# A change to a kernel

A Trainium2 kernel in Tile. Each change is traced through the code before it is run; then its result is given, and at the end why.

## The inputs

From the reference program:

~~~python
kernel_name = 'mk_gnn_ffn_d1_gnn_r16_d39c63'
~~~

The reference program's inputs, by name, type and shape:

~~~text
x: float32 [6250, 256]
src: int32 [100000]
dst: int32 [100000]
L0_gnn_W: float32 [256, 256]
L0_gnn_att_src: float32 [8, 32]
L0_gnn_att_dst: float32 [8, 32]
L0_gnn_bias: float32 [256]
L0_gnn_W_res: float32 [256, 256]
L0_gnn_ln1_g: float32 [256]
L0_gnn_ln1_b: float32 [256]
L0_gnn_ln2_g: float32 [256]
L0_gnn_ln2_b: float32 [256]
L0_gnn_ffn_w1: float32 [256, 1024]
L0_gnn_ffn_b1: float32 [1024]
L0_gnn_ffn_w2: float32 [1024, 256]
L0_gnn_ffn_b2: float32 [256]
L0_ffn_Wr: float32 [256, 8]
L0_ffn_br: float32 [8]
L0_ffn_ln_g: float32 [8, 256]
L0_ffn_ln_b: float32 [8, 256]
L0_ffn_W1: float32 [8, 256, 1024]
L0_ffn_b1: float32 [8, 1024]
L0_ffn_W2: float32 [8, 1024, 256]
L0_ffn_b2: float32 [8, 256]
~~~

## The kernel

This version passes the check below. Parts that the changes do not touch are left out, as marked.

~~~python
from contextlib import ExitStack, nullcontext
import concourse.bass as bass
import concourse.tile as tile
from concourse import mybir
from concourse._compat import with_exitstack
from concourse.masks import make_identity
F32 = mybir.dt.float32
BF16 = mybir.dt.bfloat16
I32 = mybir.dt.int32
U32 = mybir.dt.uint32
AF = mybir.ActivationFunctionType
ALU = mybir.AluOpType
# ... lines 13 to 15 left out
P = 128
# ... lines 17 to 20 left out
G = 4
W32 = 32
BIG = float(1 << 20)
ROOM = {"PE": 7.5, "DVE": 7.6, "ACT": 5.0, "POOL": 2.6, "SP": 1e9}
EDGES = {"PE": 1.3, "DVE": 2.0}
BEHIND = {"PE": 0.5, "DVE": 1.4}
ROOM_AFTER = {"PE": 3.9, "DVE": 3.5, "ACT": 3.5, "POOL": 2.6, "SP": 1e9}
QUEUE = 40.0
def other_path(tc, env):
    nc = tc.nc
    (NT, NP, H, HD, D, DA, DT, ET, NE) = (env[k] for k in
                                          ("NT", "NP", "H", "HD", "D", "DA", "DT", "ET", "NE"))
# ... lines 33 to 36 left out
        env[k] for k in ("acc_lo", "acc_hi", "KHI", "abp", "srct", "dstt", "ident", "pcol", "jrow",
                         "zeros"))
    with ExitStack() as octx:
        op = octx.enter_context(tc.tile_pool(name="op", bufs=1))
        ops = octx.enter_context(tc.tile_pool(name="ops", bufs=1, space=PSUM))
        before = op.tile([P, P], F32, name="before")
# ... lines 43 to 64 left out
            same = op.tile([P, P], F32, name="same")
# ... lines 66 to 116 left out
        nc.sync.dma_start(accd[NP:, :], zeros[:, :DA])
        with tc.For_i(0, NT) as t:
            hb = op.tile([P, DT], F32, name="hb")
            nc.sync.dma_start(hb, tab_s[bass.ds(t * P, P), :])
            ab = op.tile([P, DA], F32, name="ab")
# ... lines 122 to 126 left out
        with tc.For_i(0, ET) as i:
# ... lines 128 to 130 left out
            ge = op.tile([P, 2 * H], F32, name="ge")
            gather(gh, tab_s, ci[:, 0:1])
            gather(ga, tab_a, ci[:, 0:1])
            gather(ge, tab_e, ci[:, 1:2])
            nc.vector.tensor_add(ga, ga, ge[:, :H])
            nc.vector.scalar_tensor_tensor(ga, ga, SLOPE, ga, op0=ALU.mult, op1=ALU.max)
            nc.vector.tensor_sub(ga, ga, ge[:, H:])
            msg = op.tile([P, DA], F32, name="omsg")
# ... lines 139 to 142 left out
            po = ops.tile([P, DA], F32, name="po")
            nc.tensor.matmul(po, same, msg, start=True, stop=True)
            so = op.tile([P, DA], F32, name="so")
# ... lines 146 to 153 left out
def gnn_moe_kernel(
    ctx: ExitStack,
# ... lines 156 to 181 left out
):
    nc = tc.nc
    N, D = x.shape
    H, HD = att_src.shape
    NE = src.shape[0]
    F = ffn_w1.shape[1]
    E = Wr.shape[1]
    KD = D // P
    KF = F // P
    NT = -(-N // P)
    NP = NT * P
    LAST = N - (NT - 1) * P
    DA = D + H
# ... lines 195 to 199 left out
    while EP < ET:
# ... lines 201 to 207 left out
        groups.append((EP, m))
        EP += G * m
    NQ = len(groups)
    NW = NQ * G
    runs = []
    for q, (t0, m) in enumerate(groups):
        if not runs or runs[-1][1] != m:
            runs.append([q, m, t0, 0, 0])
# ... lines 216 to 221 left out
    BT = 256
    BJ = BT // P
    NB = (2 * N + E * (BT - 1)) // BT
    NS = min(NB, -(-(2 * N + E * BT // 2) // BT))
    NF = min(NS, -(-2 * N // BT) + 1)
    AHEAD = 3
    NX = NB + NS - NF + AHEAD
    turn_of = list(range(NF - (NS - NF)))
    for i in range(NS - NF):
        turn_of += [NF - (NS - NF) + i, NF + i]
    turn_of += range(NS, NX)
# ... lines 233 to 239 left out
    GHI = min([q for q in range(NQ) if groups[q][0] * P >= edge], default=NQ)
# ... lines 241 to 248 left out
    cp = ctx.enter_context(tc.tile_pool(name="const", bufs=1))
    dp = ctx.enter_context(tc.tile_pool(name="dram", bufs=1, space=DRAM))
    rp = ctx.enter_context(tc.tile_pool(name="route", bufs=1))
    gnn = ctx.enter_context(ExitStack())
    gp = gnn.enter_context(tc.tile_pool(name="gnn", bufs=1))
# ... lines 254 to 264 left out
    accd = dp.tile([NP + P, DA], F32, name="accd")
    acc_lo = gp.tile([P, KHI + 2, DA], F32, name="acc_lo")
    hi_pool = ctx.enter_context(ExitStack())
    acc_hi = hi_pool.enter_context(tc.tile_pool(name="hi", bufs=1, side="right")).tile(
        [P, NT + 1 - KHI, DA], F32, name="acc_hi")
# ... lines 270 to 275 left out
    gdp = gnn.enter_context(tc.tile_pool(name="gdp", bufs=2))
    before = gnn.enter_context(ExitStack())
    op_ = before.enter_context(tc.tile_pool(name="before", bufs=1, side="right"))
# ... lines 279 to 286 left out
    PR_B1, PR_G, PR_B = 0, E * KF, E * KF + E * KD
    PR_FB1 = PR_B + E * KD
    PR_L1G, PR_L1B = PR_FB1 + KF, PR_FB1 + KF + KD
# ... lines 290 to 311 left out
    after = cp.tile([P, P], F32, name="after")
# ... lines 313 to 327 left out
    pe = cp.tile([P, E, KF + 2 * KD], F32, name="pe")
# ... lines 329 to 333 left out
    def first_group(t):
        share = min(1.0, (t * P / N) ** 0.5)
        e = NE * share - 5.0 * (NE * share * (1.0 - share)) ** 0.5
        return max([q for q in range(NQ) if groups[q][0] * P <= e], default=0)
# ... lines 338 to 393 left out
    with ExitStack() as actx:
        ap_ = actx.enter_context(tc.tile_pool(name="a1", bufs=1, side="right"))
        aw = actx.enter_context(tc.tile_pool(name="aw", bufs=3, side="right"))
        aps = actx.enter_context(tc.tile_pool(name="aps", bufs=2, space=PSUM))
        ap1 = actx.enter_context(tc.tile_pool(name="ap1", bufs=1, space=PSUM))
# ... lines 399 to 446 left out
        for r0, w, c0 in ((PR_B1, KF, 0), (PR_G, KD, KF), (PR_B, KD, KF + KD)):
# ... lines 448 to 483 left out
        for i0, (t0, t1) in enumerate(sets):
# ... lines 485 to 498 left out
            xt = aw.tile([P, G, KD, P], F32, name="xt", bufs=2)
            for j in range(n):
# ... lines 501 to 511 left out
                for k in range(KD):
                    nc.scalar.activation(xt[:, j, k, :], tp[:, k, :], AF.Identity,
# ... lines 514 to 516 left out
                for k in range(KD):
                    nc.tensor.matmul(ph, xt[:, j, k, :], wc[:, k, :], start=k == 0,
# ... lines 519 to 530 left out
            nc.sync.dma_start(xt_d[t0:t1].rearrange("t p c -> p t c"),
                              xt[:, :n].rearrange("p t k c -> p t (k c)"))
# ... lines 533 to 560 left out
        red = ap_.tile([P, 1], F32, name="red")
        nc.vector.tensor_sub(tmp[:, :, 1:], drf[:, :, 1:], drf[:, :, :P - 1])
        nc.vector.memset(tmp[:, :, 0:1], 0.0)
        nc.vector.tensor_reduce(red, tmp.rearrange("p c e -> p (c e)"), axis=AX.X, op=ALU.min)
        nc.vector.tensor_scalar(bad[:, 2:3], red, 0.0, None, op0=ALU.is_lt)
# ... lines 566 to 607 left out
        first = wb[:, :NW].rearrange("p (q j) -> p q j", j=G)
        gi = ap_.tile([P, NQ], I32, name="gi")
        kff = ap_.tile([P, NQ], F32, name="kff")
        nc.vector.tensor_copy(gi, first[:, :, 0])
# ... lines 612 to 621 left out
        nc.vector.tensor_scalar(kff, kff, float(P), None, op0=ALU.mult)
        sn = ap_.tile([P, NQ], F32, name="sn")
        for j in range(G):
            q = slice(j * W32, (j + 1) * W32)
            nc.vector.tensor_scalar(sn[q], first[q, :, j], pcol[q], float(-j * W32), op0=ALU.add,
# ... lines 627 to 630 left out
        nc.vector.tensor_sub(sn, first[:, :, 0], kff)
# ... lines 632 to 639 left out
        nc.vector.scalar_tensor_tensor(limit, first[:, :, 0], P - 0.5, limit, op0=ALU.add,
                                       op1=ALU.min)
        wl = ap_.tile([P, NW], F32, name="wl")
        nc.vector.scalar_tensor_tensor(
            wl.rearrange("p (q j) -> p q j", j=G), first, W32 - 0.5,
# ... lines 645 to 654 left out
        nc.vector.tensor_reduce(red, real, axis=AX.X, op=ALU.max)
        nc.vector.tensor_scalar(bad[:, 3:4], red, 0.0, None, op0=ALU.is_gt)
        nc.vector.tensor_sub(real[:, 1:], endt[:, 0, 1:], endt[:, 1, :EP - 1])
        nc.vector.memset(real[:, 0:1], 0.0)
        nc.vector.tensor_reduce(red, real, axis=AX.X, op=ALU.min)
        nc.vector.tensor_scalar(bad[:, 4:5], red, 0.0, None, op0=ALU.is_lt)
        badr = ap_.tile([P, 1], F32, name="badr")
        nc.vector.tensor_reduce(badr, bad, axis=AX.X, op=ALU.max)
        pc = ap1.tile([P, 1], F32, name="pb")
        nc.tensor.matmul(pc, ones, badr, start=True, stop=True)
        good = ap_.tile([P, 1], F32, name="good")
        nc.vector.tensor_scalar(good, pc, 0.5, None, op0=ALU.is_lt)
        nc.vector.tensor_scalar(other, pc, 0.5, None, op0=ALU.is_gt)
        stmp = lrf.rearrange("p c e -> p (c e)")[:, :EP]
        nc.vector.tensor_scalar(stmp, srct, float(DUMMY), good, op0=ALU.subtract, op1=ALU.mult)
        nc.vector.tensor_scalar(srce, stmp, float(DUMMY), None, op0=ALU.add)
        for c in range(NCW - 1, max(CHI, NCW - 2) - 1, -1):
            fetch_nodes(c, ap_, 2)
        split_rows(ap_)
    with tc.If(nc.values_load(other[0:1, 0:1], min_val=0, max_val=1) > 0):
        other_path(tc, locals())
    before.close()
    gw = gnn.enter_context(tc.tile_pool(name="gw", bufs=1))
    w1_sb = gw.tile([P, KD, F], F32, name="w1_sb")
    w2_sb = gw.tile([P, KF, D], F32, name="w2_sb")
# ... lines 680 to 688 stand in the diff
    edges = gnn.enter_context(ExitStack())
    bg = edges.enter_context(tc.tile_pool(name="bg", bufs=4))
    bw = edges.enter_context(tc.tile_pool(name="bw", bufs=2))
    bps = edges.enter_context(tc.tile_pool(name="bps", bufs=1, space=PSUM))
    right = ctx.enter_context(ExitStack())
    live = {}
    def step_tiles(s, a):
        q, i = order[s]
        t0, m = groups[q]
        return a[:, t0:t0 + G * m].rearrange("p (j m) -> p j m", m=m)[:, :, i]
    def fetch(s):
        gs = bg.tile([P, G, DT], F32, name="gs")
        q, i = order[s]
        t0, m = groups[q]
        for j in range(G):
            t = t0 + j * m + i
            nc.gpsimd.indirect_dma_start(
                out=gs[:, j, :], out_offset=None, in_=tab_s,
                in_offset=bass.IndirectOffsetOnAxis(ap=srce[:, t:t + 1], axis=0))
        live[s, "gs"] = gs
    def spread(s):
        q, i = order[s]
        oh = bw.tile([P, G, W32], F32, name="oh", bufs=6)
# ... lines 712 to 715 left out
        if i == 0:
            qd = bw.tile([P, G, 2 * H], F32, name="qd", bufs=3)
# ... lines 718 to 721 left out
    def turn_spread(s):
        po = cps.tile([P, KD, 2 * P], F32, name="pt", bufs=2)
        nc.tensor.transpose(po[:, 0, :P], live[s, "oh"].rearrange("p j r -> p (j r)"), ident)
        oht = bw.tile([P, P], F32, name="oht")
        nc.scalar.activation(oht, po[:, 0, :P], AF.Copy)
        live[s, "oht"] = oht
    def give(s):
# ... lines 729 to 731 left out
        fac = bw.tile([P, G * 2 * H], F32, name="fac")
        nc.scalar.activation(fac, pz, AF.Copy)
        live[s, "pz"] = fac
    def weigh(s):
        gs = live.pop((s, "gs"))
        ww = bw.tile([P, G, 2 * H], F32, name="ww")
        nc.vector.tensor_tensor(ww, gs[:, :, D:],
                                live.pop((s, "pz")).rearrange("p (j c) -> p j c", j=G), op=ALU.mult)
        msg = bw.tile([P, G, DA], F32, name="msg")
# ... lines 741 to 746 left out
    def add_tiles(s):
        q, i = order[s]
        last = i == groups[q][1] - 1
        oh, msg = live.pop((s, "oh")), live.pop((s, "msg"))
        if i == 0:
            live[q, "pl"] = bps.tile([P, DA], F32, name="pl")
        pl = live[q, "pl"]
        for j in range(G):
            nc.tensor.matmul(pl[j * W32:(j + 1) * W32, :], oh[:, j, :], msg[:, j, :],
                             start=i == 0, stop=last)
        if last:
            part = bw.tile([P, DA], F32, name="part")
            nc.scalar.activation(part, pl, AF.Copy)
            live[q, "part"] = part
    def behind_group(f):
        def g(s):
            q, i = order[s]
            if i == groups[q][1] - 1:
                f(q)
        return g
    @behind_group
    def place(q):
        oh2 = bw.tile([P, P], F32, name="oh2")
        nc.vector.tensor_scalar(oh2, jrow[:, :P], snloc[:, q:q + 1], None, op0=ALU.is_equal)
        live[q, "oh2"] = oh2
    @behind_group
    def add_nodes(q):
# ... lines 774 to 780 stand in the diff
    @behind_group
    def sum_up(q):
        half = acc_hi if q >= GHI else acc_lo
        k = nc.vector.value_load(kfi[0:1, q:q + 1], min_val=0, max_val=half.shape[1] - 2)
        to = half[:, bass.ds(k, 2), :]
        nc.vector.tensor_add(to, to, live.pop((q, "p2")))
    STAGES = ((sum_up, 6), (weigh, 3), (give, 2), (add_tiles, 4), (place, 4), (turn_spread, 1),
              (spread, 0), (add_nodes, 5), (fetch, 0))
    LASTST = 6
    class Task:
        def __init__(self, fn, eng, cost, deps=(), take=None, free=None):
            self.fn, self.eng, self.cost, self.take, self.free = fn, eng, cost, take, free
            self.deps = []
            for d in deps:
                d, gap = d if isinstance(d, tuple) else (d, None)
                if gap is None:
                    gap = 0 if d.eng == eng == "DVE" else 1
                self.deps.append((d, gap))
            self.step = None
    pending, urgent = [], []
    held = []
    def task(*a, **k):
        t = Task(*a, **k)
        if urgent:
            pending.insert(urgent[0], t)
            urgent[0] += 1
        else:
            pending.append(t)
        return t
    def run_tasks(s, room):
        more = True
        while more:
            more = False
            for t in list(pending):
                if ((t.take and held.count(t.take) == 2) or room[t.eng] <= 0.0
                        or any(d.step is None or d.step + gap > s for d, gap in t.deps)):
                    continue
                pending.remove(t)
                t.step = s
                room[t.eng] -= t.cost
                if t.take:
                    held.append(t.take)
                if t.free:
                    held.remove(t.free)
                t.fn()
                more = True
    def back(tasks, n):
        return tasks[-n:][:1] if len(tasks) >= n else []
    def turn(src, to, env, scale=None):
        n = env["n"]
        pt = cps.tile([P, KD, 2 * P], F32, name="pt", bufs=2)
        for j in range(n):
            for k in range(KD):
                nc.tensor.transpose(pt[:, k, j * P:(j + 1) * P], src[:, j, k * P:(k + 1) * P],
                                    ident)
        xt = cw.tile([P, KD, 2 * P], F32, name=f"turned_{to}")
        if scale is None:
            nc.scalar.activation(xt[:, :, :n * P], pt[:, :, :n * P], AF.Copy)
        else:
            for k in range(KD):
                nc.scalar.activation(xt[:, k, :n * P], pt[:, k, :n * P], AF.Identity,
                                     bias=scale[:, KD + k:KD + k + 1], scale=scale[:, k:k + 1])
        env[to] = xt
    def up(c, env, w1, func, b):
        W = env["n"] * P
        if c % 2 == 0:
            env["ph"] = cps.tile([P, 2, 2 * P], F32, name="ph", bufs=2)
        ph = env["ph"]
        for k in range(KD):
# ... lines 850 to 856 stand in the diff
        if j == 0 and c0 == 0:
            env["py"] = cps.tile([P, 2, D], F32, name="py", bufs=2)
        if c0 == 0 and "row" in env:
            nc.tensor.matmul(env["py"][:, j, :], one3, env["row"], start=True, stop=False)
        for c in range(c0, c1):
            nc.tensor.matmul(env["py"][:, j, :], env["ht", c][:, j * P:(j + 1) * P], w2[:, c, :],
                             start=c == 0 and "row" not in env, stop=c == KF - 1)
    turns, downs_, ups_ = [], [], []
    waiting = []
    def net(env, src, deps, w1, w2, func, b, more=(), scale=None, more2=()):
        n = env["n"]
        tn = task(lambda: turn(src(), "in", env, scale and scale()), "PE", 0.3 * n,
                  [*deps, *[(d, 0) for d in back(ups_, 2)]])
        free = [(d, 0) for d in back(downs_, 2)]
        ups = [task(lambda c=c: up(c, env, w1(), func, b()), "PE", 0.46 * n, [tn, *more, *free])
               for c in range(KF)]
        dn = []
        for j in range(n):
            for c in range(0, KF, 2):
                dn.append(task(lambda j=j, c=c: down(j, c, c + 2, env, w2()), "PE", 0.92,
                               [(dn[-1], 0)] if dn else [ups[-1], *more2],
                               take=None if dn else "py"))
        if not urgent:
            before = [t for t in waiting if t.step is None]
            for t in before:
                pending.remove(t)
            every = KF // len(before) if before else 1
            for i, t in enumerate(before):
                pending.insert(pending.index(ups[min((i + 1) * every, KF) - 1]) + 1, t)
            waiting[:] = dn
        turns.append(tn)
        ups_.append(ups[-1])
        downs_.append(dn[-1])
        return dn[-1]
    mv3 = rp.tile([P, NT, 2], F32, name="mv3")
    top = rp.tile([P, NT, 8], F32, name="top")
    topi = rp.tile([P, NT, 8], U32, name="topi")
    slots = [rp.tile([P, NT], I32, name=f"slot{k}") for k in range(2)]
    xes = {}
    def load_nodes(t0, n, env):
        xin = cw.tile([P, 2, D], F32, name="xin", bufs=3)
        res = cw.tile([P, 2, D], F32, name="res")
        full = min(t0 + n, NT - 1) if LAST < P else t0 + n
        if full < t0 + n:
            nc.vector.memset(xin[:, n - 1, :], 0.0)
        if full > t0:
            nc.sync.dma_start(xin[:, :full - t0, :],
                              x[t0 * P:full * P, :].rearrange("(t p) d -> p t d", p=P))
        if full < t0 + n:
            nc.sync.dma_start(xin[:LAST, n - 1, :], x[(NT - 1) * P:N, :])
        nc.sync.dma_start(res[:, :n],
                          res_d[t0 * P:(t0 + n) * P, :].rearrange("(t p) d -> p t d", p=P))
        env["xin"], env["res"] = xin, res
    def divide(t0, n, env):
        a = acc_lo[:, t0:t0 + n, :] if t0 <= KHI else acc_hi[:, t0 - KHI:t0 - KHI + n, :]
        if t0 == KHI:
            nc.vector.tensor_tensor(a, a, acc_hi[:, 0:n, :], op=ALU.add)
        rd = cw.tile([P, 2, H], F32, name="rd")
        nc.vector.reciprocal(rd[:, :n], a[:, :, D:])
        av_ = a[:, :, :D].rearrange("p t (h d) -> p t h d", h=H)
        nc.vector.tensor_tensor(av_, av_, rd[:, :n, :, None].to_broadcast([P, n, H, HD]),
                                op=ALU.mult)
        res = env["res"]
        nc.vector.tensor_add(res[:, :n], res[:, :n], a[:, :, :D])
    def norm_out(n, env):
        o = env["res"]
        mv = cw.tile([P, 2, 2], F32, name="mvc")
        r = cw.tile([P, 2], F32, name="rc")
        for j in range(n):
            bn(cw, mv[:, j, :], o[:, j, :])
        rstd(cw, r[:, :n], mv[:, :n, 1], EPS)
        nm = cw.tile([P, 2], F32, name="nm")
        nc.vector.scalar_tensor_tensor(nm[:, :n], mv[:, :n, 0], -1.0, r[:, :n], op0=ALU.mult,
                                       op1=ALU.mult)
        env["nm"], env["r"] = nm, r
    def norm_rows(n, env):
        for j in range(n):
            oj = env["res"][:, j, :]
# ... lines 935 to 942 stand in the diff
        xn = env["xin"]
        nc.vector.tensor_add(xn[:, :n], xn[:, :n], env["py"][:, :n])
    def norm_new(t0, n, env):
        for j in range(n):
            bn(cw, mv3[:, t0 + j, :], env["xin"][:, j, :])
        v = mv3[:, t0:t0 + n, 1]
        rr = cw.tile([P, 2], F32, name="rr", bufs=4)
        nb = cw.tile([P, 2], F32, name="nb", bufs=4)
        vv = cw.tile([P, 4], F32, name="vv", bufs=4)
        rs = cw.tile([P, 4], F32, name="rs", bufs=4)
        for i, e in enumerate((EPS2, EPS)):
            nc.vector.tensor_scalar(vv[:, i * n:(i + 1) * n], v, e, None, op0=ALU.add)
        rsqrt(cw, rs[:, :2 * n], vv[:, :2 * n])
        nc.vector.tensor_mul(rr[:, :n], rs[:, :n], rs[:, n:2 * n])
        nc.vector.tensor_mul(rr[:, :n], rr[:, :n], vv[:, :n])
        nc.vector.scalar_tensor_tensor(nb[:, :n], mv3[:, t0:t0 + n, 0], -1.0, rs[:, :n],
                                       op0=ALU.mult, op1=ALU.mult)
        env["rr"], env["nb"], env["rs"] = rr, nb, rs
    def store_new(t0, n, env):
        for j in range(n):
# ... lines 963 to 966 left out
    def place_of(u):
        return units[u + 1][1] if u % 2 == 0 and u + 1 < len(units) else 0
    def make_normed(n, env, u):
        if u % 2 == 0:
            xes[u // 2] = cw.tile([P, 4, DX], F32, name="xe")
        xe = xes[u // 2][:, place_of(u):place_of(u) + 2, :D]
        for j in range(n):
            nc.scalar.activation(xe[:, j, :], env["xin"][:, j, :], AF.Identity,
                                 bias=env["nb"][:, j:j + 1], scale=env["rs"][:, j:j + 1])
        env["xe"] = xe
    def logits(n, env):
        pl = cps.tile([P, 2, 2 * P], F32, name="ph", bufs=2)[:, 0, :]
        for j in range(n):
            for k in range(KD):
                nc.tensor.matmul(pl[:, j * E:(j + 1) * E], env["rt"][:, k, j * P:(j + 1) * P],
                                 wr_sb[:, k, :], start=k == 0, stop=k == KD - 1)
        lt = cw.tile([P, 2 * E], F32, name="lt")
        nc.scalar.activation(lt[:, :n * E], pl[:, :n * E], AF.Copy)
        env["pl"] = lt
    def choose(t0, n, env):
        for j in range(n):
            lg = cw.tile([P, E], F32, name="lg")
            nc.vector.scalar_tensor_tensor(lg, env["pl"][:, j * E:(j + 1) * E],
                                           env["rr"][:, j:j + 1], br_bc, op0=ALU.mult,
                                           op1=ALU.add)
# ... lines 992 to 998 stand in the diff
    def first_product(n, env):
        py = cps.tile([P, 2, D], F32, name="py", bufs=2)
        for j in range(n):
            nc.tensor.matmul(py[:, j, :], one3, brow[:, 0, :], start=True, stop=False)
            for k in range(KD):
                nc.tensor.matmul(py[:, j, :], env["xt"][:, j, k, :], wres[:, k, :], start=False,
# ... lines 1005 to 1011 stand in the diff
        nc.sync.dma_start(res_d[t0 * P:(t0 + n) * P, :].rearrange("(t p) d -> p t d", p=P),
                          env["rg"][:, :n])
# ... lines 1014 to 1020 stand in the diff
        ab = task(lambda: take_product(n, env), "ACT", 0.3 * n,
                  [pr, *[(d, 0) for d in back(firsts, 2)]], free="py")
        firsts.append(task(lambda: store_first(t0, n, env), "SP", 0.0, [ab]))
    stores, loads, turned, added, normed, chosen_, scattered = [], [], [], [], [], [], []
    def node_loads(u):
        t0, n, _ = units[u]
        env = {"n": n, "row": brow[:, 1, :]}
        loads.append(task(lambda: load_nodes(t0, n, env), "SP", 0.0,
                          [(firsts[u], 0), *[(d, 0) for d in back(turned, 2) + back(added, 2)
                                             + back(normed, 3) + back(stores, 3)]]))
        return env
    def node_unit(u, env):
        t0, n, _ = units[u]
# ... lines 1034 to 1043 stand in the diff
        stores.append(task(lambda: store_new(t0, n, env), "SP", 0.0, [(tk, 2)]))
        free = scattered[u - 4] + scattered[u - 3] if u >= 4 and u % 2 == 0 else []
        mn = task(lambda: make_normed(n, env, u), "ACT", 0.55 * n,
                  [nn, *[(d, 0) for d in free]])
        tn = task(lambda: turn(env["xe"], "rt", env), "PE", 0.3 * n,
                  [mn, *[(d, 0) for d in back(chosen_, 2)]])
        lo = task(lambda: logits(n, env), "PE", 0.9 * n, [tn])
        ch = task(lambda: choose(t0, n, env), "DVE", 0.65 * n, [lo])
        turned.append(turns[-1])
        normed.append(mn)
        added.append(ao)
        chosen_.append(ch)
        if t0 == KHI:
            last_hi.append(dv)
        return ch
    ecap = cp.tile([P, E], F32, name="ecap")
    nc.vector.tensor_scalar(ecap, jrow[:, :E], float(CAP), None, op0=ALU.mult)
    cnt = rp.tile([P, E], F32, name="cnt")
    nfull = rp.tile([P, E], F32, name="nfull")
    listed = rp.tile([P, 1], F32, name="listed")
    total = rp.tile([P, 1], I32, name="total")
# ... lines 1065 to 1073 left out
    def mark(t0, n, env):
# ... lines 1075 to 1077 left out
        for k in range(2):
# ... lines 1079 to 1081 left out
            oh.append(o)
# ... lines 1083 to 1096 left out
    def append(t0, n, env, c):
        xe, ex = xes[c], env["less"]
        w0 = cw.tile([P, 4], F32, name="w0")
        nc.vector.tensor_scalar(w0[:, :n], ex[:, :n], 1.0, None, op0=ALU.add)
        nc.vector.reciprocal(w0[:, :n], w0[:, :n])
        nc.vector.tensor_copy(xe.bitcast(I32)[:, :n, D], number[:, t0:t0 + n])
        nc.vector.tensor_copy(xe[:, :n, D + 1], topi[:, t0:t0 + n, 0])
        nc.vector.tensor_mul(xe[:, :n, D + 2], ex[:, :n], w0[:, :n])
        nc.vector.tensor_sub(xe[:, :n, D + 3], w0[:, :n], xe[:, :n, D + 2])
    def count(env):
        pr = cps.tile([P, 2, 2 * P], F32, name="ph", bufs=2)[:, 0, :]
        m = env["m"].rearrange("p e t -> p (e t)")
        nc.tensor.matmul(pr[:, :4 * E], after, m, start=True, stop=True)
        nc.tensor.matmul(pr[:, 4 * E:8 * E], ones, m, start=True, stop=True)
        rt = cw.tile([P, 2, 4 * E], F32, name="counts", bufs=1)
        nc.scalar.activation(rt.rearrange("p a e -> p (a e)"), pr[:, :8 * E], AF.Copy)
        env["pr"] = rt
    def rank(t0, n, env):
        pr = env["pr"]
        pos = cw.tile([P, E, 4], F32, name="pos")
        incl = cw.tile([P, E, 4], F32, name="incl")
        flat = [a.rearrange("p e t -> p (e t)") for a in (pos, incl)]
        nc.vector.tensor_tensor_scan(flat[1], seg4.rearrange("p e t -> p (e t)"), pr[:, 1], 0.0,
                                     op0=ALU.mult, op1=ALU.add)
        nc.vector.tensor_tensor(flat[0], pr[:, 0], flat[1], op=ALU.add)
        nc.vector.tensor_sub(flat[0], flat[0], pr[:, 1])
        off = cw.tile([P, E], F32, name="off")
        nc.vector.tensor_add(off, cnt, ecap)
        nc.vector.tensor_tensor(pos, pos, off[:, :, None].to_broadcast([P, E, 4]), op=ALU.add)
        for k in range(2):
            o = env["oh"][k]
            nc.vector.tensor_mul(o[:, :, :n], o[:, :, :n], pos[:, :, :n])
            sf = cw.tile([P, 4], F32, name="sf")
            nc.vector.tensor_reduce(sf[:, :n], o[:, :, :n].rearrange("p e t -> p t e"), axis=AX.X,
# ... lines 1131 to 1136 stand in the diff
        nf = cw.tile([P, 2, E], F32, name="nf", bufs=1)
        new = cw.tile([P, 2, E], F32, name="new", bufs=1)
        if final:
            for i, more in enumerate((BT // 2 - 1, BT - 1)):
                nc.vector.tensor_scalar(ci[:, i], cnt, float(more), None, op0=ALU.add)
        else:
            nc.vector.tensor_copy(ci[:, 0], cnt)
        nc.vector.tensor_scalar(ci[:, :m], ci[:, :m], BT.bit_length() - 1, None,
                                op0=ALU.arith_shift_right)
        nc.vector.tensor_copy(nf[:, :m], ci[:, :m])
        nc.vector.tensor_sub(new[:, 0], nf[:, 0], nfull)
        if final:
            nc.vector.tensor_sub(new[:, 1], nf[:, 1], nf[:, 0])
        flat = new.rearrange("p m e -> p (m e)")[:, :m * E]
        end = cw.tile([P, 2 * E], F32, name="end", bufs=1)[:, :m * E]
        nc.vector.tensor_tensor_scan(end, ones[:, :m * E], flat, 0.0, op0=ALU.mult, op1=ALU.add)
        nc.vector.tensor_scalar(end, end, listed, None, op0=ALU.add)
        start = cw.tile([P, 2 * E], F32, name="start", bufs=1)[:, :m * E]
        nc.vector.tensor_sub(start, end, flat)
        rb = cw.tile([P, 2 * E], F32, name="rb", bufs=1)[:, :m * E]
        nc.vector.tensor_sub(rb[:, :E], nfull, start[:, :E])
        if final:
            nc.vector.tensor_sub(rb[:, E:], nf[:, 0], start[:, E:])
        for i in range(m):
            r = rb[:, i * E:(i + 1) * E]
            nc.vector.scalar_tensor_tensor(r, r, float(BT), ecap, op0=ALU.mult, op1=ALU.add)
        pos = jrow[:, lo:hi]
        if final:
            assert lo <= NF
            pos = cw.tile([P, n], F32, name="posb", bufs=1)
            more = cw.tile([P, 1], F32, name="more")
            nc.vector.tensor_copy(pos, jrow[:, lo:hi])
            nc.vector.tensor_scalar(more, end[:, E - 1:E], NF + 0.5, float(-(NS - NF)),
                                    op0=ALU.is_gt, op1=ALU.mult)
            nc.vector.tensor_scalar(pos[:, NS - lo:], pos[:, NS - lo:], more, None, op0=ALU.add)
            nc.vector.scalar_tensor_tensor(
                pos[:, NF - lo:NS - lo], more[:, 0:1].to_broadcast([P, NS - NF]), BIG,
                pos[:, NF - lo:NS - lo], op0=ALU.mult, op1=ALU.add)
# ... lines 1175 to 1184 stand in the diff
        nc.vector.tensor_sub(is_, is_, ge)
# ... lines 1186 to 1192 stand in the diff
            i_ = is_[:, :, i * E:(i + 1) * E]
            nc.vector.tensor_tensor(i_, i_, jrow[:, None, :E].to_broadcast([P, n, E]), op=ALU.mult)
        nc.vector.tensor_reduce(red, is_, axis=AX.X, op=ALU.add)
        nc.vector.tensor_add(ebf[:, lo:hi], ebf[:, lo:hi], red)
        nc.vector.tensor_copy(rowi[:, lo:hi], rowf[:, lo:hi])
        nc.vector.tensor_copy(ebi[:, lo:hi], ebf[:, lo:hi])
        if not final:
            nc.vector.tensor_copy(nfull, nf[:, 0])
            nc.vector.tensor_scalar(listed, end[:, E - 1:E], float(begun), None, op0=ALU.max)
            nc.vector.tensor_add(start, cnt, ecap)
            nc.vector.tensor_copy(endi, start)
    placed, blanks = {u: [] for u in range(NT)}, []
    between = cp.tile([P, 1], F32, name="between")
    def scatter(u, j):
        t = units[u][0] + j
        n = rows(t)
        for k in range(2):
            st = nc.gpsimd.indirect_dma_start(
                out=xs, out_offset=bass.IndirectOffsetOnAxis(ap=slots[k][:n, t:t + 1], axis=0),
                in_=xes[u // 2][:n, place_of(u) + j, :], in_offset=None)
            tc.add_to_no_dep_group("slots", st.ins)
            placed[u].append(st.ins)
            for i in blanks:
                tc.add_manual_dep(st.ins, i.name, mybir.DependencyInfo(
                    mybir.DependencyClass.Sync, mybir.DependencyReason.DATA),
                    reason="the zeros come first")
            tc.declare_no_dep(st.ins, group="slots", reason="each token has slots of its own")
            nc.gpsimd.memset(between, 0.0)
    def clear(e):
# ... lines 1222 to 1226 left out
        blanks.append(st.ins)
    def chunk_tasks(us, final, before_final):
        t0, n = units[us[-1]][0], sum(units[u][1] for u in us)
        env = {}
        mk = task(lambda: mark(t0, n, env), "DVE", 0.9, [chosen_[u] for u in us])
        we = task(lambda: weight(t0, n, env), "ACT", 2.8, [mk])
        ad = task(lambda: append(t0, n, env, us[0] // 2), "DVE", 1.0, [we])
        co = task(lambda: count(env), "PE", 0.6, [mk])
        rk = task(lambda: rank(t0, n, env), "DVE", 2.6, [co])
# ... lines 1236 to 1241 left out
        assert final or hi <= NF + 1
        li = task(lambda: enlist(lo, hi, final, begun), "DVE", 3.6, [rk])
        sc = []
        for u in us:
            scattered.append([task(lambda u=u, j=j: scatter(u, j), "POOL", 2.6,
                                   [rk, ad, (stores[u], 0), *[(d, 0) for d in cleared]])
                              for j in range(units[u][1])])
            sc += scattered[-1]
        if before_final:
            cleared.extend([task(lambda e=e: clear(e), "SP", 0.0, [li]) for e in range(E)])
        if final:
            final_list.append(li)
        sure.append((begun, us[-1] + 1, [*sc, li]))
    def load_weights(b, env):
        e = nc.sync.value_load(ebi[0:1, b:b + 1], min_val=0, max_val=E - 1)
        w1b = moew[env["pool"]].tile([P, KD, F], F32, name="w1b")
        nc.sync.dma_start(w1b, W1[bass.ds(e, 1)].rearrange("e (k p) f -> p (e k) f", p=P))
        env["w1"] = w1b
    def load_seconds(b, env):
        e = nc.sync.value_load(ebi[0:1, b:b + 1], min_val=0, max_val=E - 1)
        ew = moew[env["pool"]]
        w2b = ew.tile([P, KF, D], F32, name="w2b")
        b2b = ew.tile([P, D], F32, name="b2b")
        nc.sync.dma_start(w2b, W2[bass.ds(e, 1)].rearrange("e (c p) d -> p (e c) d", p=P))
        nc.sync.dma_start(b2b, b2[bass.ds(e, 1), :].to_broadcast([P, D]))
        env["w"] = env["w1"], w2b, b2b
    def load_block(b, env):
# ... lines 1269 to 1273 left out
        if b < NS:
            for u, i in ((u, i) for u in placed for i in placed[u]):
                if u < env["units"]:
# ... lines 1277 to 1282 left out
    def load_params(b, env):
        e = nc.vector.value_load(ebi[0:1, b:b + 1], min_val=0, max_val=E - 1)
        pc = cw.tile([P, 1, KF + 2 * KD], F32, name="pc", bufs=3)
# ... lines 1286 to 1296 left out
    def finish(env):
        yb = cw.tile([P, 2, D], F32, name="yb", bufs=3)
        n = env["n"]
        nc.vector.tensor_tensor(yb[:, :n], env["py"][:, :n],
                                env["w"][2][:, None, :].to_broadcast([P, n, D]), op=ALU.add)
        env["yb"] = yb
    def weigh_block(env):
        for j in range(env["n"]):
            nc.scalar.activation(env["yb"][:, j, :], env["yb"][:, j, :], AF.Copy,
                                 scale=env["wt"][:, j:j + 1])
    def give_back(b, j, env):
        st = nc.gpsimd.indirect_dma_start(
            out=out, out_offset=bass.IndirectOffsetOnAxis(ap=tos[:, b, j:j + 1], axis=0),
            in_=env["yb"][:, j, :], in_offset=None, compute_op=ALU.add, bounds_check=N - 1,
            oob_is_err=False)
        tc.add_to_no_dep_group("given", st.ins)
        for i in env.setdefault("back", []):
            tc.declare_no_dep(st.ins, i, reason="a block holds a token once")
        env["back"].append(st.ins)
    def block_loads(i):
        b = turn_of[i]
# ... lines 1318 to 1327 stand in the diff
        env["lw2"] = task(lambda: load_seconds(b, env), "SP", 0.0,
                          [env["lw"], *[blocks[j] for j in user]])
        env["lx"] = task(lambda: load_block(b, env), "SP", 0.0, [*needs, *free])
        env["lp"] = task(lambda: load_params(b, env), "DVE", 0.4, [needs[-1], *free])
        ahead.append((b, env))
    def block_unit(b, env):
        n = env["n"]
        no = task(lambda: note(b, env), "DVE", 0.6,
                  [(env["lx"], 2), *[(d, 0) for d in back(stored, 4)]])
        dn = net(env, lambda: env["xb"], [(env["lx"], 2), env["lp"]], lambda: env["w1"],
                 lambda: env["w"][1], AF.Gelu, lambda: env["pc"][:, 0, :],
                 more=[(env["lw"], 2)], scale=lambda: env["pc"][:, 0, KF:],
                 more2=[(env["lw2"], 2)])
        firsts_up.append(ups_[-1])
        fi = task(lambda: finish(env), "DVE", 0.35 * n, [dn, *[(d, 0) for d in back(stored, 3)]],
                  free="py")
        wb_ = task(lambda: weigh_block(env), "ACT", 0.45 * n, [fi, no])
        for j in range(n):
            wb_ = task(lambda j=j: give_back(b, j, env), "POOL", 2.6, [wb_])
        stored.append(wb_)
        blocks.append(fi)
        notes.append(no)
    units = [(t, 2) for t in range(NT - 2, 0, -2)]
    if NT % 2:
        units.append((0, 1))
    units = [(t, n, order.index((first_group(t), groups[first_group(t)][1] - 1)))
             for t, n in units]
    assert all(first_group(t) >= GHI for t, n, f in units if t > KHI)
# ... lines 1356 to 1360 left out
    blocks, stored, cleared, sure, chunked, moew, last_hi, ahead = [], [], [], [], [0], [], [], []
    pools = []
    EARLY = 10
    final_list, there = [], None
    LATER = {6: (w1_sb, ffn_w1.rearrange("(k p) f -> p k f", p=P)),
             7: (l2g_bc, ln2_g[None, :].to_broadcast([P, D])),
             9: (w2_sb, ffn_w2.rearrange("(c p) d -> p c d", p=P))}
    s, u, since, was_nodes, loaded = 0, 0, [], False, {}
    with tc.manual_schedule():
        nc.sync.dma_start(xs[E * CAP:, :].rearrange("(p r) d -> p r d", r=2),
                          blank[:, None, :].to_broadcast([P, 2, DX]))
        while s < NG + LASTST or pending or u < len(units) or len(blocks) < NS:
            for g in range(s, min(s + EARLY, NG)):
                if chunk_of[order[g][0]] not in gds:
                    fetch_nodes(chunk_of[order[g][0]])
            for f, d in STAGES:
                if 0 <= s - d < NG:
                    f(s - d)
            if s in LATER:
                nc.scalar.dma_start(*LATER[s])
            if s == NG + LASTST:
                edges.close()
# ... lines 1383 to 1396 stand in the diff
                if (u < len(units) and units[u][2] <= s - LASTST
                        and not (ahead and was_nodes)):
                    was_nodes = True
                    if u == len(units) - 1:
                        urgent.append(0)
                    if u not in loaded:
                        loaded[u] = node_loads(u)
                    node_unit(u, loaded[u])
                    since.append(u)
                    u += 1
                    if u < min(len(units), len(firsts)):
                        loaded[u] = node_loads(u)
                    if u % 2 == 0 or u == len(units):
                        chunk_tasks(since, u == len(units), u == len(units) - 1)
                        since = []
                    urgent.clear()
                elif ahead:
                    was_nodes = False
                    block_unit(*ahead.pop(0))
                else:
                    break
# ... lines 1418 to 1425 left out
            if there is None and final_list and final_list[0].step is not None and len(blocks) > NS - 2:
                there = nc.values_load(total[0:1, 0:1], min_val=0, max_val=NX)
        if NS < NX:
            with tc.If(there > NS):
                while pending or len(blocks) < NX:
                    nb = len(blocks) + len(ahead)
                    if len(ahead) < 2 and nb < NX:
                        block_loads(nb)
                    if ahead:
                        block_unit(*ahead.pop(0))
# ... lines 1436 to 1442 left out
def kernel(**inputs):
# ... lines 1444 to 1450 left out
    for name in _INS:
        a = _np.ascontiguousarray(inputs[name])
        arrays[f"in_{name}_dram"] = a
        args.append(nc.dram_tensor(f"in_{name}_dram", a.shape, _mybir.dt.from_np(a.dtype), kind="ExternalInput").ap())
    for i, (shape, dtype) in enumerate(_OUTS):
        dt = _mybir.dt.from_np(_np.dtype(dtype))
        args.append(nc.dram_tensor(f"out_{i}_dram", shape, dt, kind="ExternalOutput").ap())
# ... lines 1458 to 1462 left out
~~~

## The check

Each version is built for the chip and then run in the instruction-level simulator with its race detector on. The run must end, and the outputs must be finite and agree with the reference within bounds. A version can fail by a data race, a semaphore race, a deadlock, NaN or inf, wrong values, a read of memory that it has not written, or a refusal by the build. The simulator fills memory that was never written with NaN and refuses most reads of bytes that still belong to an earlier tile. Tile gives a tile its slot at its first write; tiles of one tag take their slots in the order in which the code first writes them, while other ready work may be reordered; a deadlock over slots is found when the kernel is built.

## Change 1, to the kernel above

~~~diff
--- before.py
+++ after.py
@@ -680,9 +680,10 @@
     nc.scalar.dma_start(wr_sb, Wr.rearrange("(k p) e -> p k e", p=P))
     br_bc = bcast(br[None, :], "br_bc", E, gw)
     l2g_bc = gw.tile([P, D], F32, name="l2g_bc")
-    first_ = ctx.enter_context(ExitStack())
-    fp = first_.enter_context(tc.tile_pool(name="first", bufs=2, side="right"))
-    wres = fp.tile([P, KD, D], F32, name="wres", bufs=1)
+    ew0 = gnn.enter_context(tc.tile_pool(name="moew1", bufs=1))
+    early = ew0.tile([P, KD, F], F32, name="w1b").rearrange("p k (i c) -> p (k i) c", c=2 * D)
+    assert KD * F == 8 * D and P * KD == D
+    wres = ew0.tile([P, KF, D], F32, name="w2b")[:, :KD, :]
     nc.scalar.dma_start(wres, W_res.rearrange("(k p) d -> p k d", p=P))
     cw = gnn.enter_context(tc.tile_pool(name="cw", bufs=2))
     cps = gnn.enter_context(tc.tile_pool(name="cps", bufs=1, space=PSUM))
@@ -774,7 +775,7 @@
         part, oh2 = live.pop((q, "part")), live.pop((q, "oh2"))
         p2 = cps.tile([P, KD, 2 * P], F32, name="pt", bufs=2).rearrange("p k c -> p (k c)")[:, :DA]
         nc.tensor.matmul(p2, oh2, part, start=True, stop=True)
-        added = bw.tile([P, 2, DA], F32, name="added")
+        added = bw.tile([P, 2, DA], F32, name="added", bufs=1)
         for b in range(2):
             nc.scalar.activation(added[:, b, :], p2, AF.Copy, scale=here[:, b, q:q + 1])
         live[q, "p2"] = added
@@ -850,7 +851,7 @@
             nc.tensor.matmul(ph[:, c % 2, :W], w1[:, k, c * P:(c + 1) * P], env["in"][:, k, :W],
                              start=k == 0, stop=k == KD - 1)
         for e in range(c - 1, c + 1) if c % 2 else ():
-            ht = cw.tile([P, 2 * P], F32, name="ht", bufs=2 * KF)
+            ht = cw.tile([P, 2 * P], F32, name="ht", bufs=3 * KF // 2)
             nc.scalar.activation(ht[:, :W], ph[:, e % 2, :W], func, bias=b[:, e:e + 1], scale=1.0)
             env["ht", e] = ht
     def down(j, c0, c1, env, w2):
@@ -935,8 +936,8 @@
             nc.scalar.activation(oj, oj, AF.Identity, bias=env["nm"][:, j:j + 1],
                                  scale=env["r"][:, j:j + 1])
     def add_out(n, env):
-        o = cw.tile([P, 2, D], F32, name="o", bufs=1)
-        nc.vector.tensor_tensor(o[:, :n], env["res"][:, :n],
+        o = env["res"]
+        nc.vector.tensor_tensor(o[:, :n], o[:, :n],
                                 l2g_bc[:, None, :].to_broadcast([P, n, D]), op=ALU.mult)
         nc.vector.tensor_add(env["xin"][:, :n], env["xin"][:, :n], o[:, :n])
     def take_up(t0, n, env):
@@ -992,7 +993,7 @@
             nc.vector.max(top[:, t0 + j, :], lg)
             nc.vector.max_index(topi[:, t0 + j, :], top[:, t0 + j, :], lg)
     def load_first(t0, n, env):
-        xt = fp.tile([P, 2, KD, P], F32, name="xtf")
+        xt = early[:, env["u"] % 2, :].rearrange("p (t k c) -> p t k c", t=2, k=KD)
         nc.sync.dma_start(xt[:, :n].rearrange("p t k c -> p t (k c)"),
                           xt_d[t0:t0 + n].rearrange("t p c -> p t c"))
         env["xt"] = xt
@@ -1005,7 +1006,7 @@
                                  stop=k == KD - 1)
         env["py"] = py
     def take_product(n, env):
-        rg = fp.tile([P, 2, D], F32, name="rg")
+        rg = early[:, 2 + env["u"] % 2, :].rearrange("p (t d) -> p t d", t=2)
         nc.scalar.activation(rg[:, :n], env["py"][:, :n], AF.Copy)
         env["rg"] = rg
     def store_first(t0, n, env):
@@ -1014,7 +1015,7 @@
     firsts, first_loads = [], []
     def first_unit(u):
         t0, n, _ = units[u]
-        env = {}
+        env = {"u": u}
         first_loads.append(task(lambda: load_first(t0, n, env), "SP", 0.0,
                                 [(d, 0) for d in back(firsts, 2)]))
         pr = task(lambda: first_product(n, env), "PE", 0.95 * n, [(first_loads[-1], 2)], take="py")
@@ -1034,10 +1035,10 @@
         dv = task(lambda: divide(t0, n, env), "DVE", 0.85 * n, [loads[u]])
         no = task(lambda: norm_out(n, env), "DVE", 0.6 * n + 1.9, [dv])
         nr = task(lambda: norm_rows(n, env), "ACT", 0.5 * n, [no])
-        ao = task(lambda: add_out(n, env), "DVE", 0.7 * n, [nr])
         dn = net(env, lambda: env["res"], [nr], lambda: w1_sb, lambda: w2_sb,
                  AF.Gelu_apprx_tanh, lambda: prm[:, PR_FB1:PR_FB1 + KF],
                  scale=lambda: prm[:, PR_L2G:PR_L2G + 2 * KD])
+        ao = task(lambda: add_out(n, env), "DVE", 0.7 * n, [turns[-1]])
         tk = task(lambda: take_up(t0, n, env), "DVE", 0.35 * n, [dn, ao], free="py")
         nn = task(lambda: norm_new(t0, n, env), "DVE", 0.6 * n + 2.6,
                   [tk, *[(d, 0) for d in back(chosen_, 3)]])
@@ -1131,6 +1132,7 @@
                                     op=ALU.add)
             nc.vector.tensor_copy(slots[k][:, t0:t0 + n], sf[:, :n])
         nc.vector.tensor_add(cnt, cnt, incl[:, :, 3])
+    LIST = 46
     def enlist(lo, hi, final, begun):
         n, m = hi - lo, 1 + final
         ci = cw.tile([P, 2, E], I32, name="ci", bufs=1)
@@ -1175,10 +1177,9 @@
             nc.vector.tensor_sub(total_f, end[:, m * E - 1:], more)
             nc.vector.tensor_copy(total, total_f)
         bs = pos[:, :, None].to_broadcast([P, n, m * E])
-        is_ = cw.tile([P, n * m * E], F32, name="is_", bufs=1).rearrange(
-            "p (n e) -> p n e", n=n)
-        ge = cw.tile([P, n * m * E], F32, name="ge", bufs=1).rearrange(
-            "p (n e) -> p n e", n=n)
+        assert n * m <= LIST
+        is_, ge = (cw.tile([P, LIST * E], F32, name=a, bufs=1)[:, :n * m * E].rearrange(
+            "p (n e) -> p n e", n=n) for a in ("is_", "ge"))
         nc.vector.tensor_tensor(is_, bs, start[:, None, :].to_broadcast([P, n, m * E]),
                                 op=ALU.is_ge)
         nc.vector.tensor_tensor(ge, bs, end[:, None, :].to_broadcast([P, n, m * E]), op=ALU.is_ge)
@@ -1186,7 +1187,7 @@
         nc.vector.scalar_tensor_tensor(ge, bs, float(BT), rb[:, None, :].to_broadcast([P, n, m * E]),
                                        op0=ALU.mult, op1=ALU.add)
         nc.vector.scalar_tensor_tensor(ge, ge, float(-E * CAP), is_, op0=ALU.add, op1=ALU.mult)
-        red = cw.tile([P, n], F32, name="redb", bufs=1)
+        red = cw.tile([P, LIST], F32, name="redb", bufs=1)[:, :n]
         nc.vector.tensor_reduce(red, ge, axis=AX.X, op=ALU.add)
         nc.vector.tensor_add(rowf[:, lo:hi], rowf[:, lo:hi], red)
         for i in range(m):
@@ -1318,10 +1319,9 @@
         env = {"n": 1 if NF <= b < NS else 2}
         env["units"], needs = next((u, d) for n, u, d in sure if n > b)
         free = [(d, 0) for d in blocks[i - 3:i - 2] + notes[i - 3:i - 2]] if i >= 3 else []
-        env["pool"] = 1 if len(moew) > 1 and 1 not in pools[-2:] else 0
-        user = [j for j in range(i) if pools[j] == env["pool"]][-2 + env["pool"]:][:1]
-        if env["pool"] == 0 and pools.count(0) < 2:
-            user = []
+        used = [max((j for j in range(i) if pools[j] == p), default=-1) for p in range(len(moew))]
+        env["pool"] = used.index(min(used))
+        user = [j for j in used if j == min(used) and j >= 0]
         pools.append(env["pool"])
         env["lw"] = task(lambda: load_weights(b, env), "SP", 0.0,
                          [needs[-1], *[firsts_up[j] for j in user]])
@@ -1383,14 +1383,13 @@
                 moew.append(gnn.enter_context(tc.tile_pool(name="moew3", bufs=1)))
             if len(firsts) < len(units) and len(firsts) <= s + 1:
                 first_unit(len(firsts))
-            if len(firsts) == len(units) and firsts[-1].step is not None and fp:
-                first_.close()
-                fp = None
-            if last_hi and last_hi[0].step is not None and not moew and not fp:
+            if len(firsts) == len(units) and firsts[-1].step is not None and not moew:
+                moew.append(ew0)
+            if last_hi and last_hi[0].step is not None and len(moew) == 1:
                 hi_pool.close()
-                moew.append(ctx.enter_context(tc.tile_pool(name="moew", bufs=2, side="right")))
+                moew.append(ctx.enter_context(tc.tile_pool(name="moew2", bufs=1, side="right")))
             nb = len(blocks) + len(ahead)
-            if moew and len(ahead) < 1 + len(moew) and nb < NS and any(n > turn_of[nb]
+            if len(ahead) < len(moew) and nb < NS and any(n > turn_of[nb]
                                                                        for n, _, _ in sure):
                 block_loads(nb)
             while sum(t.cost for t in pending if t.eng == "PE") < QUEUE:
~~~

### Trace

1. Hunks in order.
 - `wres`, the `xtf` tiles and the `rg` tiles leave the right-side pool `first`. They become views of tiles `w1b` and `w2b` in the new left pool `ew0`, bufs=1.
 - `added` goes to bufs=1.
 - `ht` goes from `2 * KF` to `3 * KF // 2` slots.
 - `add_out` writes into `env["res"]` and tile `o` is dropped.
 - `load_first` and `take_product` index `early` by `env["u"] % 2`, and `first_unit` supplies `u`.
 - Task `ao` moves behind `net` and depends on `turns[-1]`.
 - `enlist` gives `is_`, `ge` and `redb` a fixed size from `LIST = 46`.
 - `block_loads` picks the least recently used pool.
 - The main loop appends `ew0`, then `moew2` with bufs=1, and the bound on `ahead` becomes `len(moew)`.

2. Shapes of `early`. `P * KD == D` always holds when D is a multiple of 128. `KD * F == 8 * D` gives F = 8 * 128 = 1024, so KF = 8. For KD = 2, D = 256 and c = 512, so `(k i)` has 4 slices. `xt` uses slices 0 and 1 (2 * 2 * 128 = 512 elements). `rg` uses slices 2 and 3 (2 * 256 = 512). In general the split needs 1024 divisible by 2D, and `(k i)` = 8D/2D = 4. `wres` takes KD of 8 rows. The views fit.

3. Who writes `early` before it is read? `load_first` writes `xt[:, :n]` and `first_product` reads `xt[:, j]` for j < n. `take_product` writes `rg[:, :n]` and `store_first` reads the same. Unit 2 reuses the slices of unit 0 behind `back(firsts, 2)`, which is `firsts[0]`, the store. `env = {"u": u}` is set before either task runs. This closes.

4. Is handing `ew0` to the experts safe? The new `w1b` and `w2b` tiles take the one slot of their tags after the release of `early` and `wres`. `moew.append(ew0)` needs `firsts[-1].step is not None`. Each earlier store sits in the chain through `back(firsts, 2)` or earlier in the pending SP order. Block 0 must have its load emitted after the last reads; the final `firsts` entry follows the last product and copy. The remaining store is the one before it, with equal or earlier dependencies. This closes.

5. `added` with one slot. `add_nodes` of group q is at stage distance 5 and `sum_up` at 6. In `STAGES`, `(sum_up, 6)` runs first and `add_nodes` runs near the end. At step s, `sum_up(s-6)` therefore pops and reads `p2` of the older group before `add_nodes(s-5)` writes the next. One slot suffices, even for groups of one step.

6. `add_out` in place. Does the transpose still see the unscaled rows? `turn` reads `src()` = `env["res"]` in task `tn`, and `ao` waits for `turns[-1]`. `net` has just appended this `tn`, so that is the right one. The gap is 1 because the engines differ. `load_nodes` of unit u waits for `added[u-2]`, so the two `res` slots are free in time. `take_up` still waits for both `dn` and `ao`. `l2g_bc` keeps its load at step 7. This closes.

7. Pool choice in `block_loads`. With 3 pools, `used` for i = 3 is [0, 1, 2], so pool 0 is taken and `user` = [0]. `firsts_up[0]` exists if `len(blocks)` = i - len(ahead) > i - 3, that is len(ahead) < 3, which `len(ahead) < len(moew)` gives. With one pool, i = 1 needs ahead empty, and the bound gives that too. `lw` waits for the last up and `lw2` for `finish`, which is the last reader of `b2b`. This closes.

8. `enlist`. `n * m <= LIST` depends on `lo` and `hi`, whose lines are left out, so it stays undecided. The slices have the same contents as before.

9. Space. `o`, 4 `ht` slots, one `added` slot, the `first` pool and one expert set at the right go away, and `ew0` comes earlier. The whole total cannot be formed because pool contents are left out.

10. `ht` with 12 slots, ordinary case. Net v writes tiles 8v..8v+7. The tile 12 back is net v-2, c+4 for c < 4, and net v-1, c-4 for c >= 4. The first kind is covered by `free = back(downs_, 2)`. The second needs net v-1's `down(1, 0, 2)`, its dn4, emitted before `up(5)`, which writes `ht` 4 and 5. Nothing in `ups` depends on it. The only help is the reordering in `net`. With 8 waiting downs, `every` = 1 and dn_i is put behind `ups[i]`. dn4 stands before `ups[5]`, and dn5 before `ups[7]`, which writes 6 and 7 over 2 and 3. With a net of n = 1 there are 4 downs, `every` = 2 and dn0 stands behind `ups[1]`. The ordinary order holds, just.

11. Is there a net for which this reordering is skipped? Yes: `if not urgent`. The last node unit runs with `urgent.append(0)`. `task` then inserts its tasks at the front of `pending`, and the downs of net v-1 stay behind all of them. Its ups need `tn`, perhaps nothing in `more`, and `downs_[v-2]`. None of these is net v-1's downs.

12. Are those downs still pending then? The loop adds units while pending PE cost is under 40. A block of n = 2 costs 0.6 + 7.36 + 7.36 and a node unit about 17.7. PE room is at most 7.5 a step. The last unit goes through divide and norm (step s), `norm_rows` (s+1), `turn` (s+2), ups (s+3). At most about 22 units of PE work leave in between. From a backlog of 33 to 40, at least 10 to 18 remain, and the 7.36 of net v-1's downs are at its tail. The gate `downs_[v-2]` falls right behind `ups[7]` of net v-1, before its downs.

13. Following it. At the next step the urgent `up(0..7)` cost 7.36 of at most 7.5 and are emitted first, then at most dn0 of v-1. The ScalarE write of `ht` 4 needs the slot of v-1's `ht` 0, still to be read by v-1's dn4. One step later the urgent downs, again at the front, take 7.36. Their third, `down(0, 4, 6)`, reads `ht` 4. On TensorE it stands before v-1's dn4. The Trainium skill states that MATMULs start and complete in program order and ScalarE is strict FIFO. TensorE waits for `ht` 4, ScalarE waits for v-1's dn4, and that stands behind the waiting matmul: a cycle. With 16 slots, net v took only slots of v-2, which `free` covers.

14. What could avert it? A shallow backlog when the last unit comes, for example if few blocks are sure by then, or `py` held twice so the urgent downs wait. The lines with the room calculation are left out, so this is likely and not certain.

15. Weighing. Views, in-place rows, pool rotation and `added` close. `LIST` and space cannot be formed. The one unguarded access is the urgent net's `ht` 4 to 7 over the previous net's `ht` 0 to 3. If it bites, it is a deadlock over slots, found at build. That is the forecast, with real doubt about the backlog depth.

Verdict before the run: it deadlocks (chance of passing: 47 in 100).

### Result

The version deadlocked.

~~~text
DeadlockException: Deadlock detected!
Tile ht_7597 (needed by I-7598, InstActivation from kernel.py::855) is waiting for a slot of tag 'ht' (without tag= or offset=, a tile's tag is its name) of pool 'cw' (bufs=12); all of that tag's slots are held by ht_7357, ht_7359, ht_7366, ht_7368, ht_7375, ht_7377, ht_7484, ht_7486, ht_7493, ht_7495, ht_7588, ht_7590.
Tile pt_7684 (needed by I-7685, InstMatmult from kernel.py::777) is waiting for a slot of tag 'pt' (without tag= or offset=, a tile's tag is its name) of pool 'cps' (bufs=2); all of that tag's slots are held by pt_7610, pt_7676.
Tile gs_7927 (needed by I-7930, InstDMACopy from kernel.py::706) is waiting for a slot of tag 'gs' (without tag= or offset=, a tile's tag is its name) of pool 'bg' (bufs=4); all of that tag's slots are held by gs_7444, gs_7541, gs_7689, gs_7782.
Tile w2b_8073 (needed by I-8075, InstDMACopy from kernel.py::1266) is waiting for a slot of tag 'w2b' (without tag= or offset=, a tile's tag is its name) of pool 'moew1' (bufs=1); all of that tag's slots are held by w2b_7475.
If the tiles on a line above must be live at the same time, raise bufs= for their tag or give some of them another tag.
  line 1457, in kernel: with _tile.TileContext(nc) as tc:
~~~

## Trying a fix

Tile ht_7597 wants a thirteenth `ht` slot at line 855, while 12 are held. The change cut `bufs=2 * KF` to `3 * KF // 2`, but `free` in `net` still names only `downs_` two nets back. The numbers likely read: previous net 7357 to 7377 plus 7484 and 7486; this net 7493, 7495, 7588, 7590. Its fifth tile needs the previous net's first, whose last reader is that net's `down(n - 1, 0, 2)`. Queue order does not secure this: w2b_7475 was written after 7377, and `(env["lw2"], 2)` keeps downs back two steps while ups pass. ScalarE then waits for a read that comes later on TensorE; the `pt`, `gs` and `w2b` waits likely follow. Needed: each later pair of ups must wait for the freeing down. More slots would spend the space that the change saved.

~~~diff
--- before.py
+++ after.py
@@ -863,5 +863,5 @@
             nc.tensor.matmul(env["py"][:, j, :], env["ht", c][:, j * P:(j + 1) * P], w2[:, c, :],
                              start=c == 0 and "row" not in env, stop=c == KF - 1)
-    turns, downs_, ups_ = [], [], []
+    turns, downs_, ups_, readers = [], [], [], []
     waiting = []
     def net(env, src, deps, w1, w2, func, b, more=(), scale=None, more2=()):
@@ -870,6 +870,9 @@
                   [*deps, *[(d, 0) for d in back(ups_, 2)]])
         free = [(d, 0) for d in back(downs_, 2)]
-        ups = [task(lambda c=c: up(c, env, w1(), func, b()), "PE", 0.46 * n, [tn, *more, *free])
-               for c in range(KF)]
+        ups = []
+        for c in range(KF):
+            gate = ups[-1:] + (readers[c // 2 - KF // 4:][:1] if c >= KF // 2 else [])
+            ups.append(task(lambda c=c: up(c, env, w1(), func, b()), "PE", 0.46 * n,
+                            [tn, *more, *free, *[(d, 0) for d in gate]]))
         dn = []
         for j in range(n):
@@ -889,4 +892,5 @@
         ups_.append(ups[-1])
         downs_.append(dn[-1])
+        readers[:] = dn[-(KF // 2):]
         return dn[-1]
     mv3 = rp.tile([P, NT, 2], F32, name="mv3")
~~~

Ups 4 and 5 now wait for the down that last reads tiles 0 and 1 of the previous net, ups 6 and 7 for the next one, urgent or not. At most 8 + 4 tiles are live, so 12 slots suffice. Chaining the ups keeps an even and an odd one on the same `ph`. Every new edge points to an earlier task, so the queue can drain. Left over are the unseen space total and another order-dependent slot wait or race that this deadlock hid. Chance of passing: 72 in 100.

The patched version passed the check.

The run confirms that the patched order closes the slot wait and that nothing else stops the check; it was not run on a chip. It does not prove which net each number belongs to. The patch cures the fault and keeps the 12 slots. It orders a little more than the slots ask: `up(4)` and `up(6)` write no `ht` yet also wait. Gating only `up(5)` and `up(7)`, with the chain kept, would order the same `ht` writes, but that form was not run, and neither was the chain alone.

## Why change 1 failed

What decides is that under `tc.manual_schedule()` an engine works in the order in which its instructions are emitted, and that a slot's new tile waits for the last reader of the tile it replaces; the check applies both. The TensorE side of the cycle is I-7685, which waits for a `pt` slot, and copies out of `pt` in `turn` and `turn_spread` queue on ScalarE behind I-7598.

Before the change, `bufs=2 * KF` let a net reuse only tiles of the net two back, and `free` covers those.

On a chip. The build stops while the instructions are being ordered, so no program exists and nothing reaches a chip.

The trace in hindsight. Right reuse, wrong route. Step 10 has the pair right: the later net's `ht` 4 waits for the earlier net's `ht` 0.

Its close, "The ordinary order holds, just", is false. List order is not emission order: `run_tasks` skips unready tasks, and the gaps of 1 and 2 let ups pass the downs placed before them.

Step 15, "The one unguarded access is the urgent net's", is false for the same reason. The `gs` fetches still run, so the urgent case is unlikely here.

Step 13, "TensorE waits for `ht` 4", does not fit this run, in which it waits for a `pt` slot. It also counts the last unit with two tiles: `units.append((0, 1))` gives that unit one tile when `NT` is odd, and its eight ups then cost 3.68, not 7.36.

Steps 12 and 14 guessed at the backlog. The doubts of steps 8 and 9, `LIST` and space, are settled by the patched version, which keeps both parts of the change and passes.

To carry over. When a change cuts the slots of a tag, find for each new write the last reader of the tile it replaces, and check that this reader never stands, in its engine's order, behind something that waits for the new write or for work queued behind it. A dependency that has the reader emitted first secures this. Position in a task list alone does not, where the scheduler skips tasks that are not ready.
